# Weight prologue reworked: staging buffers, order of the hi/lo splits, split of the last two expert weights in pieces, and one reordering in the drain steps

A Trainium2 kernel in raw Bass, reviewed for correctness before it was run.

## The reference

~~~python
import numpy as np
import jax
import jax.numpy as jnp
def _softmax(x, axis=-1):
    return jax.nn.softmax(x, axis=axis)
def _gelu(x):
    return jax.nn.gelu(x, approximate=True)
def _silu(x):
    return jax.nn.silu(x)
def _sigmoid(x):
    return jax.nn.sigmoid(x)
def _layernorm(x, axis=-1, eps=1e-05):
    m = jnp.mean(x, axis=axis, keepdims=True)
    v = jnp.var(x, axis=axis, keepdims=True)
    return (x - m) / jnp.sqrt(v + eps)
def _scatter_add(tgt, idx, src, axis=0):
    return tgt.at[idx].add(src)
def _segment_sum(src, seg, n):
    return jax.ops.segment_sum(src, seg, n)
kernel_name = 'mk_seq_preln_d1_jaxref_r2_728c2d'
def setup_inputs(seed: int=0):
    np.random.seed(seed)
    _w = jnp.asarray
    def _L0_attn_setup():
        import jax, jax.numpy as jnp
        import numpy as np
        FP32_EPS = 1.1920929e-07
        def rms_norm(x):
            return x * jax.lax.rsqrt(jnp.mean(x * x, axis=-1, keepdims=True) + FP32_EPS)
        key = jax.random.key(seed)
        k1, k2, k3, k4 = jax.random.split(key, 4)
        n_embd, n_qkv = (512, 512)
        B, T = (4, 4096)
        def casted_init(k, out_f, in_f):
            s = 3.0 ** 0.5 * in_f ** (-0.5)
            return jax.random.uniform(k, (out_f, in_f), jnp.float32, -s, s)
        return {'x': jax.random.normal(k1, (B, T, n_embd), jnp.float32), 'w_qkv': casted_init(k2, 3 * n_qkv, n_embd), 'w_swiglu': casted_init(k3, 2 * n_embd, n_qkv), 'w_out': casted_init(k4, n_embd, n_embd)}
    _L0_attn_in = _L0_attn_setup()
    def _L0_ffn_setup():
        import jax, jax.numpy as jnp
        import numpy as np
        E = 8
        K = 2
        B, S, H = (4, 1024, 512)
        key = jax.random.key(seed)
        k1, k2, k3 = jax.random.split(key, 3)
        hidden_states = jax.random.normal(k1, (B, S, H), dtype=jnp.float32)
        weight = jax.random.normal(k2, (E, H, H), dtype=jnp.float32) * 0.02
        bias = jnp.zeros((E, H), dtype=jnp.float32)
        router_weight = jax.random.normal(k3, (E, H), dtype=jnp.float32) * 0.01
        router_bias = jnp.zeros((E,), dtype=jnp.float32)
        return {'hidden_states': hidden_states, 'weight': weight, 'bias': bias, 'router_weight': router_weight, 'router_bias': router_bias}
    _L0_ffn_in = _L0_ffn_setup()
    _d = {'L0_attn_x': _L0_attn_in['x'], 'L0_attn_w_qkv': _L0_attn_in['w_qkv'], 'L0_attn_w_swiglu': _L0_attn_in['w_swiglu'], 'L0_attn_w_out': _L0_attn_in['w_out'], 'L0_ffn_weight': _L0_ffn_in['weight'], 'L0_ffn_bias': _L0_ffn_in['bias'], 'L0_ffn_router_weight': _L0_ffn_in['router_weight'], 'L0_ffn_router_bias': _L0_ffn_in['router_bias']}
    _x0 = _d['L0_attn_x']
    _d['L0_attn_x'] = jax.random.normal(jax.random.fold_in(jax.random.key(seed), 1), (8, 1024, 512), dtype=_x0.dtype)
    del _x0
    return _d
def reference(L0_attn_x, L0_attn_w_qkv, L0_attn_w_swiglu, L0_attn_w_out, L0_ffn_weight, L0_ffn_bias, L0_ffn_router_weight, L0_ffn_router_bias):
    def _L0_attn_ref(x, w_qkv, w_swiglu, w_out):
        import jax, jax.numpy as jnp
        import numpy as np
        FP32_EPS = 1.1920929e-07
        def rms_norm(x):
            return x * jax.lax.rsqrt(jnp.mean(x * x, axis=-1, keepdims=True) + FP32_EPS)
        qkv = jnp.einsum('btd,ed->bte', rms_norm(x), w_qkv)
        q, k, v = jnp.split(qkv, 3, axis=-1)
        q = rms_norm(q)
        k = rms_norm(k)
        w = jnp.exp(k)
        kv = w * v
        w = jnp.cumsum(w, axis=1)
        kv = jnp.cumsum(kv, axis=1)
        y = kv / (w + 1e-06)
        y = jax.nn.sigmoid(q) * y
        uv = jnp.einsum('bte,fe->btf', y, w_swiglu)
        u, g = jnp.split(uv, 2, axis=-1)
        return x + jnp.einsum('btd,ed->bte', u * jax.nn.silu(g), w_out)
    def _L0_ffn_ref(hidden_states, weight, bias, router_weight, router_bias):
        import jax, jax.numpy as jnp
        import numpy as np
        E = 8
        K = 2
        B, S, H = (4, 1024, 512)
        b, s, h = hidden_states.shape
        flat = hidden_states.reshape(b * s, h)
        logits = flat @ router_weight.T + router_bias
        scores = jax.nn.softmax(logits, axis=-1)
        _, topk_idx = jax.lax.top_k(scores, K)
        y = jnp.einsum('th,ehk->tek', flat, weight) + bias[None]
        sel = jnp.take_along_axis(y, topk_idx[:, :, None], axis=1)
        out = sel.sum(axis=1).reshape(b, s, h)
        return out
    x = L0_attn_x
    x = x + _L0_attn_ref(_layernorm(x, axis=-1), L0_attn_w_qkv, L0_attn_w_swiglu, L0_attn_w_out)
    x = x + _L0_ffn_ref(_layernorm(x, axis=-1), L0_ffn_weight, L0_ffn_bias, L0_ffn_router_weight, L0_ffn_router_bias)
    return x
_drawn_inputs = setup_inputs
def setup_inputs(seed=0):
    import zlib
    import numpy as np
    out = dict(_drawn_inputs(seed))
    spreads = {'L0_ffn_bias': (0.0, 0.1), 'L0_ffn_router_bias': (0.0, 0.1)}
    factors = {'L0_attn_w_qkv': 2.906}
    for name, (base, spread) in spreads.items():
        noise = np.random.default_rng([zlib.crc32(name.encode()), seed]).standard_normal(out[name].shape)
        drawn = base * np.exp(spread * noise) if base else spread * noise
        out[name] = jnp.asarray(drawn.astype(out[name].dtype))
    for name, factor in factors.items():
        out[name] = (out[name] * factor).astype(out[name].dtype)
    return out
~~~

## The kernel before

This version passed the check below.

~~~python
import numpy as np
import concourse.bass as bass
from concourse import mybir
from contextlib import ExitStack
T = 64
H = 512
E = 8
GROUPS = [29, 23, 12]
LN_EPS = 1e-05
RMS_EPS = 1.1920929e-07
Q1 = 1.0 + RMS_EPS
Q0 = LN_EPS * RMS_EPS
MAGIC = 12582912.0
HALF = 0.5 - 1.0 / 256.0
def build_program(nc, x, wq, wk, wv, wu, wg, wo, wm, bm, wr, br, consts, out):
    f32, f32r = mybir.dt.float32, mybir.dt.float32r
    bf16, u32, i32 = mybir.dt.bfloat16, mybir.dt.uint32, mybir.dt.int32
    ALU = mybir.AluOpType
    ACT = mybir.ActivationFunctionType
    AX = mybir.AxisListType
    NG = len(GROUPS)
    G0 = [sum(GROUPS[:g]) for g in range(NG)]
    NTS = [2 * n + E - 1 for n in GROUPS]
    J0 = [sum(NTS[:g]) for g in range(NG)]
    NJ = sum(NTS)
    group_of = [g for g in range(NG) for _ in range(GROUPS[g])]
    tile_group = [g for g in range(NG) for _ in range(NTS[g])]
    xd = x.rearrange("b (t p) h -> (b t) p h", p=128)
    od = out.rearrange("b (t p) h -> (b t) p h", p=128)
    wmv = wm.rearrange("e (k p) n -> e p k n", p=128)
    slots = [wk, wv, wq, wg, wu, wo]
    x1d = nc.dram_tensor("x1_scratch", [T * 128, H], f32).ap()
    x1v = x1d.rearrange("(t p) h -> t p h", p=128)
    x2d = [nc.dram_tensor(f"x2_scratch{g}", [GROUPS[g] * 128, H], f32).ap() for g in range(NG)]
    ysd = [nc.dram_tensor(f"y_scratch{g}", [NTS[g] * 128, H], f32).ap() for g in range(NG)]
    ixd = [nc.dram_tensor(f"index_scratch{g}", [NTS[g] * 128, 1], i32).ap() for g in range(NG)]
    ctx = ExitStack()
    with ctx:
        def sb(name, shape, dt=f32):
            return ctx.enter_context(nc.sbuf_tensor(name, shape, dt))
        def sem(name):
            return ctx.enter_context(nc.semaphore(name))
        R = sb("R", [128, E * 4096], f32r)
        F = sb("F", [128, 6 * 512], f32r)
        B = sb("B", [128, 29 * 512])
        def blk(n, m=1):
            return B[:, n * 512:(n + m) * 512]
        Rf, Ff = R[:, :].bitcast(f32), F[:, :].bitcast(f32)
        X = [blk(0), blk(1), blk(2)]
        XS, WT, KVT, EQT, DD = blk(3), blk(4), blk(5), blk(6), blk(7)
        CW, CKV, TH_, S1 = blk(8), blk(9), blk(10), blk(11)
        XX = [blk(12 + n) for n in range(4)]
        X1 = [blk(16), blk(17)]
        X2 = [blk(18), blk(19)]
        X2T = blk(20)
        ST = [blk(21, 4), blk(25, 4)]
        BB = blk(0, 8)
        XG = [blk(8 + n) for n in range(4)]
        YO = [blk(21 + n) for n in range(3)]
        CX = [blk(24 + n) for n in range(3)]
        CA = [blk(12 + n) for n in range(3)]
        CB = [blk(15 + n) for n in range(3)]
        def fr(n):
            return F[:, n * 512:(n + 1) * 512], Ff[:, n * 512:(n + 1) * 512]
        def w3(slot, part, k, lo=0, n=512):
            at = slot * 4096 + part * 2048 + k * 512 + lo
            return R[:, at:at + n]
        junk = sb("junk", [128, 512], bf16)
        ident = sb("ident", [128, 128])
        ones = sb("ones", [128, 128])
        wrs = sb("wrs", [128, 4, E])
        brc = sb("brc", [E, 1])
        LT = sb("LT", [E, 128])
        revf = sb("revf", [128, E])
        seg = sb("seg", [128, E, max(GROUPS)], bf16)
        zt = sb("zt", [128, max(NTS)], i32)
        tok = sb("tok", [128, max(GROUPS)], i32)
        trib = sb("trib", [128, 128], bf16)
        oneb = sb("oneb", [128, 128], bf16)
        eoff = sb("eoff", [128, max(NTS)])
        mh = sb("mh", [128, 2])
        NSR = 8
        mv = sb("mv", [128, NSR, 2])
        nm = sb("nm", [128, NSR])
        pa = sb("pa", [128, NSR, 2])
        pr = sb("pr", [128, NSR, 2])
        r1 = sb("r1", [128, NSR])
        ss = sb("ss", [128, NSR, 2])
        sa = sb("sa", [128, NSR, 2])
        sr = sb("sr", [128, NSR, 2])
        nq = sb("nq", [128, NSR])
        mv2 = sb("mv2", [128, NSR, 2])
        nm2 = sb("nm2", [128, NSR])
        a2 = sb("a2", [128, NSR])
        pr2 = sb("pr2", [128, NSR])
        bst = sb("bst", [128, 6])
        bst2 = sb("bst2", [128, 6])
        L = sb("L", [128, E, T])
        pos = sb("pos", [128, 2, T], u32)
        pot = sb("pot", [128, 2, T], u32)
        idx = sb("idx", [128, NJ], u32)
        etw = sb("etw", [128, NJ], i32)
        etb = sb("etb", [128, NJ], i32)
        names = ["pK", "pV", "pQ", "pG", "pU", "pO", "pX", "pH"]
        pK, pV, pQ, pG, pU, pO, pX, pH = [
            ctx.enter_context(nc.psum_tensor(n, [128, 512], f32)) for n in names]
        done = {}
        plans = {"V": [], "A": [], "P": [], "E": [], "S": []}
        esem = {k: sem(f"s_{k}") for k in plans}
        count = {k: 0 for k in plans}
        seen = {k: {} for k in plans}
        def add(q, label, i, waits, fn):
            count[q] += 1
            done[label, i] = (esem[q], count[q])
            plans[q].append((waits, fn, esem[q], 1))
        dsem = {}
        def dma(q, label, i, ring, waits, fn, n=1):
            key = (label, i % ring)
            s, c = dsem.get(key, (None, 0))
            if s is None:
                s = sem(f"d_{label}_{i % ring}")
            c += 16 * n
            dsem[key] = (s, c)
            done[label, i] = (s, c)
            plans[q].append((waits, fn, s, 16))
        def play(q, e):
            for waits, fn, s, step in plans[q]:
                for label, i in waits:
                    if i < 0:
                        continue
                    ws, v = done[label, i]
                    if seen[q].get(id(ws), 0) < v:
                        seen[q][id(ws)] = v
                        e.wait_ge(ws, v)
                r = fn(e)
                for ins in (r if isinstance(r, list) else [r]):
                    ins.then_inc(s, step)
        chainsem = sem("s_chain")
        chain = [0]
        def link(e, ins):
            chain[0] += 1
            ins.then_inc(chainsem, 1)
            e.wait_ge(chainsem, chain[0])
        v, a, p, pe = nc.vector, nc.scalar, nc.gpsimd, nc.tensor
        cons = [(ident[:, :], consts["ident"]), (trib[:, :], consts["tri"]), (oneb[:, :], consts["oneb"]),
                (revf[:, :], consts["rev"]), (seg[:, :, :], consts["seg"]), (tok[:, :], consts["tok"]),
                (eoff[:, :], consts["jrow"]),
                (wrs[:, :, :], wr.rearrange("(k p) e -> p k e", p=128)),
                (brc[:, :], br.rearrange("(e a) -> e a", a=1))]
        def load_x(i):
            dma("S", "x", i, 3, [("xs", i - 3), ("xx", i - 3), ("stat", i - 3)],
                lambda e: e.dma_start(X[i % 3], xd[i]))
        def load_w(c, src):
            dma("S", "w", c, 2, [("whi", c - 2), ("wlo", c - 2)],
                lambda e: e.dma_start(ST[c % 2].rearrange("p (k n) -> p k n", k=4), src))
        def split_hi(c, slot, src, waits=()):
            add("A", "whi", c, [("w", c)] + list(waits),
                lambda e: a.activation(R[:, slot * 4096:slot * 4096 + 2048], src, ACT.Copy))
        def split_lo(c, slot, src, q="V"):
            eng = v if q == "V" else p
            add(q, "wlo", c, [("w", c), ("whi", c)],
                lambda e: eng.tensor_tensor(R[:, slot * 4096 + 2048:slot * 4096 + 4096], src,
                                            Rf[:, slot * 4096:slot * 4096 + 2048], ALU.subtract))
        def split_w(c, slot):
            split_hi(c, slot, ST[c % 2])
            split_lo(c, slot, ST[c % 2])
        for c in range(1):
            load_x(c)
        dma("S", "const", 0, 1, [], lambda e: [e.dma_start(o, i_) for o, i_ in cons[:1]], 1)
        load_w(0, slots[0].rearrange("(k p) n -> p k n", p=128))
        load_w(1, slots[1].rearrange("(k p) n -> p k n", p=128))
        load_x(1)
        for c in range(2, 6):
            load_w(c, slots[c].rearrange("(k p) n -> p k n", p=128))
        load_x(2)
        dma("S", "const", 1, 2, [], lambda e: [e.dma_start(o, i_) for o, i_ in cons[1:]], len(cons) - 1)
        load_w(6, wmv[6])
        load_w(7, wmv[7])
        add("V", "mh", 0, [], lambda e: v.memset(mh[:, :], -0.5))
        add("V", "ones", 0, [], lambda e: v.memset(ones[:, :], 1.0))
        add("V", "zt", 0, [], lambda e: v.memset(zt[:, :], 0))
        for g in range(NG):
            dma("S", "ix0", g, NG, [("zt", 0)],
                lambda e, g=g: e.dma_start(ixd[g].rearrange("(p j) o -> p (j o)", p=128), zt[:, 0:NTS[g]]))
        def stat(i):
            r = i % NSR
            def f(e):
                link(e, v.bn_stats(bst[:, :], X[i % 3]))
                link(e, v.bn_aggr(mv[:, r, :], bst[:, :]))
                v.tensor_scalar(nm[:, r:r + 1], mv[:, r, 0:1], -1.0, None, ALU.mult)
                v.tensor_scalar(pa[:, r, 0:1], mv[:, r, 1:2], LN_EPS, None, ALU.add)
                return v.tensor_scalar(pa[:, r, 1:2], mv[:, r, 1:2], Q1, Q0, ALU.mult, ALU.add)
            add("V", "stat", i, [("x", i), ("xs", i - NSR), ("xx", i - NSR)], f)
        def pool_x(i):
            r = i % NSR
            add("P", "pr", i, [("stat", i), ("mh", 0)],
                lambda e: p.tensor_tensor(pr[:, r, :], pa[:, r, :], mh[:, :], ALU.pow))
            add("P", "r1", i, [("pr", i)],
                lambda e: p.tensor_scalar(r1[:, r:r + 1], pr[:, r, 0:1], 1.0, None, ALU.add))
            add("P", "xs", i, [("pr", i), ("x", i), ("XT", i - 1)],
                lambda e: p.tensor_scalar(XS, X[i % 3], nm[:, r:r + 1], pr[:, r, 1:2], ALU.add, ALU.mult))
            add("P", "xx", i, [("r1", i), ("x1", i - 4)],
                lambda e: p.tensor_scalar(XX[i % 4], X[i % 3], nm[:, r:r + 1], r1[:, r:r + 1], ALU.add, ALU.mult))
        def transposes(dst, src):
            for k in range(4):
                ins = pe.transpose(dst[:, k * 128:(k + 1) * 128], src[:, k * 128:(k + 1) * 128], ident[:, :])
            return ins
        held = []
        def pe_x(i):
            add("E", "XT", i, [("const", 0), ("xs", i), ("xl", i - 1), ("lg", i - 6), ("lt", i - 5)] + held,
                lambda e: transposes(pX, XS))
        def xh(i):
            add("A", "xh", i, [("XT", i), ("Qm", i - 1)], lambda e: a.activation(fr(0)[0], pX[:, :], ACT.Copy))
        def xl(i):
            add("V", "xl", i, [("xh", i), ("Qm", i - 1)],
                lambda e: v.tensor_tensor(fr(1)[0], pX[:, :], fr(0)[1], ALU.subtract))
        def token_mm(bank, slot, hi, lo):
            for k in range(4):
                th, tl = hi[:, k * 128:(k + 1) * 128], lo[:, k * 128:(k + 1) * 128]
                pe.matmul(bank[:, :], th, w3(slot, 0, k), start=(k == 0), stop=False)
                pe.matmul(bank[:, :], th, w3(slot, 1, k), start=False, stop=False)
                ins = pe.matmul(bank[:, :], tl, w3(slot, 0, k), start=False, stop=(k == 3))
            return ins
        def qkv(i):
            for label, bank, slot, free in (("Km", pK, 0, "scw"), ("Vm", pV, 1, "sckv"), ("Qm", pQ, 2, "den")):
                add("E", label, i, [("xh", i), ("xl", i), (free, i - 1), ("whi", slot), ("wlo", slot)],
                    lambda e, bank=bank, slot=slot: token_mm(bank, slot, fr(0)[0], fr(1)[0]))
        def sq(i, j):
            r = i % NSR
            add("A", f"sq{j}", i, [("Km" if j == 0 else "Qm", i), (f"ra{j}", i - NSR)],
                lambda e: a.activation(junk[:, :], (pK if j == 0 else pQ)[:, :], ACT.Square,
                                       accum_out=ss[:, r, j:j + 1]))
        def rms(i, j):
            r = i % NSR
            add("P", f"ra{j}", i, [(f"sq{j}", i)],
                lambda e: p.tensor_scalar(sa[:, r, j:j + 1], ss[:, r, j:j + 1], 1.0 / H, RMS_EPS, ALU.mult, ALU.add))
            add("P", f"rr{j}", i, [(f"ra{j}", i), ("expk", i - NSR), ("mh", 0)],
                lambda e: p.tensor_tensor(sr[:, r, j:j + 1], sa[:, r, j:j + 1], mh[:, 0:1], ALU.pow))
            if j:
                add("P", "nq", i, [("rr1", i), ("expq", i - NSR)],
                    lambda e: p.tensor_scalar(nq[:, r:r + 1], sr[:, r, 1:2], -1.0, None, ALU.mult))
        def expk(i):
            r = i % NSR
            add("A", "expk", i, [("rr0", i), ("TW", i - 1), ("kv", i - 1)],
                lambda e: a.activation(WT, pK[:, :], ACT.Exp, scale=sr[:, r, 0:1]))
        def expq(i):
            r = i % NSR
            add("A", "expq", i, [("nq", i), ("TQ", i - 1)],
                lambda e: a.activation(EQT, pQ[:, :], ACT.Exp, scale=nq[:, r:r + 1]))
        def kv(i):
            add("V", "kv", i, [("expk", i), ("Vm", i), ("TKV", i - 1)],
                lambda e: v.tensor_tensor(KVT, WT, pV[:, :], ALU.mult))
        def tr(i):
            add("E", "TW", i, [("expk", i)], lambda e: transposes(pK, WT))
            add("E", "TKV", i, [("kv", i)], lambda e: transposes(pV, KVT))
            add("E", "TQ", i, [("expq", i)], lambda e: transposes(pQ, EQT))
        def scan(i):
            for label, t_, bank, buf, init, war in (("scw", "TW", pK, CW, 1e-06, "den"), ("sckv", "TKV", pV, CKV, 0.0, "y")):
                def f(e, bank=bank, buf=buf, init=init):
                    for k in range(4):
                        first = init if i % 8 == 0 else buf[:, k * 128 + 127:k * 128 + 128]
                        ins = v.tensor_tensor_scan(buf[:, k * 128:(k + 1) * 128], ones[:, :],
                                                   bank[:, k * 128:(k + 1) * 128], first, ALU.mult, ALU.add)
                    return ins
                add("V", label, i, [(t_, i), ("ones", 0), (label, i - 1), (war, i - 1)], f)
        def y_chain(i):
            add("V", "den", i, [("TQ", i), ("scw", i), ("yl", i - 1), ("yh", i - 1)],
                lambda e: v.scalar_tensor_tensor(out=DD, in0=pQ[:, :], scalar=1.0, in1=CW, op0=ALU.add, op1=ALU.mult))
            add("V", "rec", i, [("den", i)], lambda e: v.reciprocal(DD, DD))
            add("V", "y", i, [("rec", i), ("sckv", i)], lambda e: v.tensor_tensor(DD, DD, CKV, ALU.mult))
        def yh(i):
            add("A", "yh", i, [("y", i), ("Um", i - 1)], lambda e: a.activation(fr(2)[0], DD, ACT.Copy))
        def yl(i):
            add("P", "yl", i, [("y", i), ("yh", i), ("Um", i - 1)],
                lambda e: p.tensor_tensor(fr(3)[0], DD, fr(2)[1], ALU.subtract))
        def gm(i):
            add("E", "Gm", i, [("yh", i), ("yl", i), ("s1", i - 1), ("th", i - 1), ("whi", 3), ("wlo", 3)],
                lambda e: token_mm(pG, 3, fr(2)[0], fr(3)[0]))
        def um(i):
            add("E", "Um", i, [("h", i - 1), ("whi", 4), ("wlo", 4)],
                lambda e: token_mm(pU, 4, fr(2)[0], fr(3)[0]))
        def th(i):
            add("A", "th", i, [("Gm", i), ("s1", i - 1)], lambda e: a.activation(TH_, pG[:, :], ACT.Tanh, scale=0.5))
        def hc(i):
            add("V", "s1", i, [("th", i), ("HT", i - 1)],
                lambda e: v.scalar_tensor_tensor(out=S1, in0=TH_, scalar=1.0, in1=pG[:, :], op0=ALU.add, op1=ALU.mult))
            add("V", "h", i, [("s1", i), ("Um", i)],
                lambda e: v.scalar_tensor_tensor(out=S1, in0=S1, scalar=0.5, in1=pU[:, :], op0=ALU.mult, op1=ALU.mult))
        def pe_h(i):
            add("E", "HT", i, [("h", i), ("hl", i - 1), ("x2t", i - 2)], lambda e: transposes(pH, S1))
        def hh(i):
            add("A", "hh", i, [("HT", i), ("Om", i - 1)], lambda e: a.activation(fr(4)[0], pH[:, :], ACT.Copy))
        def hl(i):
            add("V", "hl", i, [("hh", i), ("Om", i - 1)],
                lambda e: v.tensor_tensor(fr(5)[0], pH[:, :], fr(4)[1], ALU.subtract))
        def om(i):
            add("E", "Om", i, [("hh", i), ("hl", i), ("x1", i - 1), ("whi", 5), ("wlo", 5)],
                lambda e: token_mm(pO, 5, fr(4)[0], fr(5)[0]))
        def x1(i):
            r = i % NSR
            add("V", "x1", i, [("Om", i), ("xx", i), ("x1st", i - 2), ("x2n", i - 2)],
                lambda e: v.scalar_tensor_tensor(out=X1[i % 2], in0=XX[i % 4], scalar=nm[:, r:r + 1], in1=pO[:, :],
                                                 op0=ALU.subtract, op1=ALU.add))
            def f(e):
                link(e, v.bn_stats(bst2[:, :], X1[i % 2]))
                link(e, v.bn_aggr(mv2[:, r, :], bst2[:, :]))
                v.tensor_scalar(nm2[:, r:r + 1], mv2[:, r, 0:1], -1.0, None, ALU.mult)
                return v.tensor_scalar(a2[:, r:r + 1], mv2[:, r, 1:2], LN_EPS, None, ALU.add)
            add("V", "ln", i, [("x1", i), ("x2n", i - NSR)], f)
        def x2n(i):
            r = i % NSR
            add("P", "pr2", i, [("ln", i)],
                lambda e: p.tensor_tensor(pr2[:, r:r + 1], a2[:, r:r + 1], mh[:, 0:1], ALU.pow))
            add("P", "x2n", i, [("pr2", i), ("x2st", i - 2), ("XR", i - 2)],
                lambda e: p.tensor_scalar(X2[i % 2], X1[i % 2], nm2[:, r:r + 1], pr2[:, r:r + 1], ALU.add, ALU.mult))
        def store(i):
            dma("S", "x1st", i, 2, [("x1", i)], lambda e: e.dma_start(x1v[i], X1[i % 2]))
            g = group_of[i]
            at = (i - G0[g]) * 128
            dma("S", "x2st", i, 2, [("x2n", i)], lambda e: e.dma_start(x2d[g][at:at + 128, :], X2[i % 2]))
        def pe_r(i):
            add("E", "XR", i, [("x2n", i), ("hl", min(i + 1, T - 1)), ("x2t", i - 1)], lambda e: transposes(pH, X2[i % 2]))
        def x2t(i):
            add("A", "x2t", i, [("XR", i), ("LG", i - 1)], lambda e: a.activation(X2T, pH[:, :], ACT.Copy))
        def pe_lg(i):
            def f(e):
                for k in range(4):
                    ins = pe.matmul(pX[0:E, 0:128], wrs[:, k, :], X2T[:, k * 128:(k + 1) * 128], start=(k == 0), stop=(k == 3))
                return ins
            add("E", "LG", i, [("x2t", i), ("xl", min(i + 4, T - 1)), ("const", 1), ("lg", i - 1)], f)
        def lt(i):
            add("A", "lt", i, [("LG", i), ("const", 1), ("LTT", i - 1)],
                lambda e: a.activation(LT[:, :], pX[0:E, 0:128], ACT.Identity, bias=brc[:, 0:1]))
        def pe_lt(i):
            add("E", "LTT", i, [("lt", i), ("xl", min(i + 5, T - 1))],
                lambda e: pe.transpose(pX[:, 256:256 + E], LT[:, :], ident[0:E, 0:E]))
        def lg(i):
            add("V", "lg", i, [("LTT", i)], lambda e: v.tensor_copy(L[:, :, i], pX[:, 256:256 + E]))
        side, cursor = [], [0, -1]
        def pop(m=1):
            for _ in range(m):
                if not side or side[0].__name__ == "rank_mm":
                    return
                side.pop(0)()
        def route(g):
            n, t0, nt, j0 = GROUPS[g], G0[g], NTS[g], J0[g]
            last = t0 + n - 1
            base = 21 if g < NG - 1 else 12
            m = E * n
            def tmp(k, w=m):
                at = (base + k // 2) * 512 + (k % 2) * 256
                return B[:, at:at + w]
            def en(ap):
                return ap.rearrange("p (e t) -> p e t", e=E)
            LL = L[:, :, t0:t0 + n]
            t1, M1, L2, M2, rk, inc, exc, hi = [tmp(k) for k in range(8)]
            Mb = tmp(8).bitcast(bf16)[:, 0:m]
            tot = tmp(9)
            small = tmp(10, 256)
            mx, k1 = small[:, 0:n], small[:, 32:32 + n]
            hs, ls = small[:, 64:64 + n], small[:, 96:96 + n]
            ps = small[:, 128:128 + n]
            cnt, ntl, end, beg = [small[:, 160 + 8 * k:168 + 8 * k] for k in range(4)]
            ejs = B[:, (base + 6) * 512:(base + 6) * 512 + nt * E]
            waits = [("lg", last), ("wlo", 7), ("whi", 7), ("const", 1)]
            if g == NG - 1:
                waits += [("x1", last), ("x1st", last), ("x1st", last - 1), ("x2st", last), ("x2st", last - 1),
                          ("XR", last), ("x2n", last)]
            steps = [0]
            def go(fn, extra=(), label=None):
                n_ = steps[0]
                steps[0] += 1
                w = ([(f"rt{g}", n_ - 1)] if n_ else waits) + list(extra)
                def put():
                    add("V", f"rt{g}", n_, w, fn)
                    if label:
                        done[label, g] = done[f"rt{g}", n_]
                side.append(put)
            revb = revf[:, :].unsqueeze(2).broadcast_to([128, E, n])
            def pick(Ls, M):
                go(lambda e: v.tensor_reduce(mx, Ls.rearrange("p e t -> p t e"), AX.X, ALU.max))
                go(lambda e: v.tensor_tensor(en(t1), Ls, mx.unsqueeze(1).broadcast_to([128, E, n]), ALU.is_equal))
                go(lambda e: v.tensor_tensor(en(t1), en(t1), revb, ALU.mult))
                go(lambda e: v.tensor_reduce(k1, en(t1).rearrange("p e t -> p t e"), AX.X, ALU.max))
                go(lambda e: v.tensor_tensor(en(M), revb, k1.unsqueeze(1).broadcast_to([128, E, n]), ALU.is_equal))
            def floor_(dst, src, mul, extra):
                go(lambda e: v.tensor_scalar(dst, src, mul, extra, ALU.mult, ALU.add))
                go(lambda e: v.tensor_scalar(dst, dst, MAGIC, MAGIC, ALU.add, ALU.subtract))
            pick(LL, M1)
            go(lambda e: v.scalar_tensor_tensor(out=en(L2), in0=en(M1), scalar=-3.0e38, in1=LL, op0=ALU.mult, op1=ALU.add))
            pick(en(L2), M2)
            go(lambda e: v.tensor_tensor(Mb, M1, M2, ALU.add), label="rm")
            def rank_mm():
                def f(e):
                    pe.matmul(pX[:, 0:m], trib[:, :], Mb, start=True, stop=True)
                    return pe.matmul(pX[:, 256:256 + m], oneb[:, :], Mb, start=True, stop=True)
                add("E", "RM", g, [("rm", g), ("lg", min(cursor[0] - 4, T - 1)), ("lt", min(cursor[0] - 3, T - 1)), ("xl", min(cursor[0] + 1, T - 1))], f)
                if g < NG - 1:
                    held.append(("rk", g))
            side.append(rank_mm)
            go(lambda e: v.tensor_copy(en(tmp(12)), seg[:, :, 0:n]))
            go(lambda e: v.tensor_copy(rk, pX[:, 0:m]), [("RM", g)])
            go(lambda e: v.tensor_copy(tot, pX[:, 256:256 + m]), label="rk")
            go(lambda e: v.tensor_tensor_scan(inc, tmp(12), tot, 0.0, ALU.mult, ALU.add))
            go(lambda e: v.tensor_tensor(exc, inc, tot, ALU.subtract))
            go(lambda e: v.tensor_tensor(rk, rk, exc, ALU.add))
            go(lambda e: v.tensor_copy(cnt, en(inc)[:, :, n - 1]))
            floor_(ntl, cnt, 1.0 / 128, 127.0 / 128 - HALF)
            go(lambda e: v.tensor_tensor_scan(end, ones[:, 0:E], ntl, 0.0, ALU.mult, ALU.add))
            go(lambda e: v.tensor_tensor(beg, end, ntl, ALU.subtract))
            go(lambda e: v.tensor_scalar(beg, beg, 128.0, None, ALU.mult))
            go(lambda e: v.tensor_tensor(en(hi), en(rk), beg.unsqueeze(2).broadcast_to([128, E, n]), ALU.add))
            for s_, M in ((0, M1), (1, M2)):
                go(lambda e, M=M: v.tensor_tensor(t1, M, hi, ALU.mult))
                go(lambda e: v.tensor_reduce(ps, en(t1).rearrange("p e t -> p t e"), AX.X, ALU.add))
                go(lambda e, s_=s_: v.tensor_copy(pos[:, s_, t0:t0 + n], ps))
                floor_(hs, ps, 1.0 / 128, -HALF)
                go(lambda e: v.tensor_scalar(hs, hs, float(1 - 128 * nt), None, ALU.mult))
                go(lambda e: v.scalar_tensor_tensor(out=ls, in0=ps, scalar=float(nt), in1=hs, op0=ALU.mult, op1=ALU.add))
                go(lambda e, s_=s_: v.tensor_copy(pot[:, s_, t0:t0 + n], ls))
            ej = ejs.rearrange("p (j e) -> p j e", e=E)
            col = tmp(9)[:, 0:nt]
            go(lambda e: v.tensor_tensor(ej, eoff[:, 0:nt].unsqueeze(2).broadcast_to([128, nt, E]),
                                         end.unsqueeze(1).broadcast_to([128, nt, E]), ALU.is_ge))
            go(lambda e: v.tensor_reduce(col, ej, AX.X, ALU.add))
            go(lambda e: v.tensor_scalar(col, col, float(E - 1), None, ALU.min))
            go(lambda e: v.tensor_scalar(etb[:, j0:j0 + nt], col, 512.0, None, ALU.mult))
            go(lambda e: v.tensor_scalar(etw[:, j0:j0 + nt], col, 4096.0, None, ALU.mult), label="pos")
            def scat(t, s):
                return lambda e: p.indirect_dma_start(
                    ixd[g], bass.IndirectOffsetOnAxis(ap=pot[:, s, t0 + t:t0 + t + 1], axis=0), tok[:, t:t + 1], None)
            def start_scatters():
                for t in range(n):
                    for s in (0, 1):
                        scatters.append((g, lambda c=t * 2 + s, fn=scat(t, s): dma(
                            "P", f"scat{g}", c, 1, [("pos", g), ("ix0", g), ("const", 1)], fn)))
                scatters.append((g, load_index))
            side.append(start_scatters)
            def load_index():
                dma("S", "ixl", g, 1, [(f"scat{g}", 2 * n - 1)], lambda e: e.dma_start(
                    idx[:, j0:j0 + nt].bitcast(i32), ixd[g].rearrange("(p j) o -> p (j o)", p=128)))
        scatters = []
        def scatter_some(m):
            for _ in range(min(m, len(scatters))):
                scatters.pop(0)[1]()
        stat(0)
        pool_x(0)
        split_w(0, 0)
        pe_x(0)
        xh(0)
        xl(0)
        stat(1)
        pool_x(1)
        for c in range(1, 6):
            split_w(c, c)
        ends = [G0[g] + GROUPS[g] - 1 for g in range(NG)]
        stage = [ST[0], ST[1], blk(0, 4), ST[0], blk(0, 4), ST[1]]
        freed = [("Km", T - 1), ("Vm", T - 1), ("Qm", T - 1), ("Gm", T - 1), ("Um", T - 1), ("Om", T - 1)]
        before = [None, None, None, 0, 2, 1]
        def load_e(n):
            w = [("whi", 6), ("wlo", 6), ("whi", 7), ("wlo", 7)] + [("pos", g) for g in range(NG - 1)]
            if n == 2:
                w = [("xx", T - 1), ("xs", T - 1), ("stat", T - 1), ("XT", T - 1)]
            if before[n] is not None:
                w = [("whi", 8 + before[n]), ("wlo", 8 + before[n])]
            dma("S", "e", n, E, w, lambda e: e.dma_start(stage[n].rearrange("p (k n) -> p k n", k=4), wmv[n]))
            done["w", 8 + n] = done["e", n]
        def e_hi(n):
            split_hi(8 + n, n, stage[n], [freed[n]])
        def e_lo(n, q="V"):
            split_lo(8 + n, n, stage[n], q)
        for i in range(T):
            cursor[0] = i
            def at(fn, j, *more):
                if 0 <= j < T:
                    fn(j, *more)
            def vec(fn, j):
                at(fn, j)
                if 0 <= j < T and cursor[1] < i:
                    pop()
            at(pe_h, i - 2)
            at(qkv, i)
            at(pe_x, i + 1)
            at(om, i - 2)
            at(pe_r, i - 3)
            at(gm, i - 1)
            at(pe_lt, i - 4)
            at(um, i - 1)
            at(pe_lg, i - 3)
            at(tr, i)
            if side and side[0].__name__ == "rank_mm":
                side.pop(0)()
                cursor[1] = i
            at(hh, i - 2)
            at(sq, i, 0)
            at(expk, i)
            at(yh, i - 1)
            at(sq, i, 1)
            at(expq, i)
            at(xh, i + 1)
            at(x2t, i - 3)
            at(th, i - 1)
            if i == T - 1:
                e_hi(0)
                e_hi(1)
            at(lt, i - 3)
            vec(scan, i - 1)
            vec(y_chain, i - 1)
            vec(hl, i - 2)
            vec(stat, i + 2)
            vec(kv, i)
            vec(xl, i + 1)
            vec(x1, i - 2)
            vec(lg, i - 4)
            vec(hc, i - 1)
            at(rms, i, 0)
            at(yl, i - 1)
            at(rms, i, 1)
            at(pool_x, i + 2)
            at(x2n, i - 2)
            at(load_x, i + 3)
            if i == T - 1:
                load_e(2)
            at(store, i - 2)
            if i == 2:
                split_w(6, 6)
                split_w(7, 7)
            if i == T - 2:
                load_e(0)
                load_e(1)
            if i < T - 1:
                scatter_some(6)
            if i - 4 in ends:
                route(ends.index(i - 4))
        TA = [pG, pU]
        YB = [pK, pV]
        def gather(J):
            g = tile_group[J]
            w = [("ixl", g), ("GT", J - 4)]
            if J < 4:
                w += [[("den", T - 1)], [("y", T - 1)], [("s1", T - 1)], [("HT", T - 1)]][J]
            if J in J0:
                w += [("x2st", ends[g] - 1), ("x2st", ends[g])]
            dma("P", "g", J, 4, w, lambda e: p.indirect_dma_start(
                XG[J % 4], None, x2d[g], bass.IndirectOffsetOnAxis(ap=idx[:, J:J + 1], axis=0)))
        def gt(J):
            w = [("g", J), ("gl", J - 2)]
            if J < 2:
                w += [("h", T - 1), ("th", T - 1)]
            add("E", "GT", J, w, lambda e: transposes(TA[J % 2], XG[J % 4]))
        def gh(J):
            w = [("GT", J), ("MM", J - 2)]
            if J < 2:
                w += [("Om", T - 1), ("Um", T - 1), ("Qm", T - 1)]
            add("A", "gh", J, w, lambda e: a.activation(fr(2 * (J % 2))[0], TA[J % 2][:, :], ACT.Copy))
        def gl(J):
            add("V", "gl", J, [("gh", J), ("MM", J - 2)],
                lambda e: v.tensor_tensor(fr(2 * (J % 2) + 1)[0], TA[J % 2][:, :], fr(2 * (J % 2))[1], ALU.subtract))
        def mm(J):
            w = [("gh", J), ("gl", J), ("ya", J - 2), ("pos", tile_group[J])]
            if J < 2:
                w += [("whi", c) for c in range(6, 14)] + [("wlo", c) for c in range(6, 14)] + [("y", T - 1), ("sckv", T - 1)]
            def f(e):
                r = e.value_load(etw[0:1, J:J + 1], min_val=0, max_val=(E - 1) * 4096)
                hi, lo = fr(2 * (J % 2))[0], fr(2 * (J % 2) + 1)[0]
                bank = YB[J % 2]
                for k in range(4):
                    wh = R[:, bass.ds(r + k * 512, 512)]
                    pe.matmul(bank[:, :], hi[:, k * 128:(k + 1) * 128], wh, start=(k == 0), stop=False)
                    pe.matmul(bank[:, :], lo[:, k * 128:(k + 1) * 128], wh, start=False, stop=False)
                    wl = R[:, bass.ds(r + (2048 + k * 512), 512)]
                    ins = pe.matmul(bank[:, :], hi[:, k * 128:(k + 1) * 128], wl, start=False, stop=(k == 3))
                return ins
            add("E", "MM", J, w, f)
        def ya(J):
            w = [("MM", J), ("yst", J - 3), ("bb", 0), ("bb", 1), ("pos", tile_group[J])]
            if J < 3:
                w += [("whi", 13), ("wlo", 13)]
            def f(e):
                r = e.value_load(etb[0:1, J:J + 1], min_val=0, max_val=(E - 1) * 512)
                return v.tensor_tensor(YO[J % 3], YB[J % 2][:, :], BB[:, bass.ds(r, 512)], ALU.add)
            add("V", "ya", J, w, f)
        def yst(J):
            g = tile_group[J]
            at = (J - J0[g]) * 128
            dma("S", "yst", J, 3, [("ya", J)], lambda e: e.dma_start(ysd[g][at:at + 128, :], YO[J % 3]))
        def comb_load(t):
            g = group_of[t]
            w = [("c1", t - 3), ("whi", 13), ("wlo", 13), ("x1st", T - 1), ("x1st", T - 2)]
            dma("S", "cx", t, 3, w + [("ost", t - 3)], lambda e: e.dma_start(CX[t % 3], x1v[t]))
            last = J0[g] + NTS[g] - 1
            for lab, s, buf in (("ca", 0, CA), ("cb", 1, CB)):
                dma("P", lab, t, 3, [("c2", t - 3), ("pos", NG - 1)] + [("yst", last - k) for k in range(3)],
                    lambda e, s=s, buf=buf: p.indirect_dma_start(
                        buf[t % 3], None, ysd[g], bass.IndirectOffsetOnAxis(ap=pos[:, s, t:t + 1], axis=0)))
        def comb(t):
            add("V", "c1", t, [("cx", t), ("ca", t)], lambda e: v.tensor_tensor(CX[t % 3], CX[t % 3], CA[t % 3], ALU.add))
            add("V", "c2", t, [("c1", t), ("cb", t)], lambda e: v.tensor_tensor(CX[t % 3], CX[t % 3], CB[t % 3], ALU.add))
        def ost(t):
            dma("S", "ost", t, 3, [("c2", t)], lambda e: e.dma_start(od[t], CX[t % 3]))
        behind = {J: [] for J in range(NJ)}
        for g in range(NG - 1):
            first, width = J0[g + 1] + 3, NTS[g + 1] - 4
            for n in range(GROUPS[g]):
                behind[first + n * width // GROUPS[g]].append(G0[g] + n)
        def bias(n):
            w = [[("wlo", 12), ("whi", 12)], [("kv", T - 1), ("TW", T - 1), ("TKV", T - 1), ("TQ", T - 1), ("yh", T - 1), ("yl", T - 1)]][n]
            dma("S", "bb", n, 2, w, lambda e: e.dma_start(
                BB[:, n * 2048:(n + 1) * 2048].rearrange("p (e n) -> p e n", e=4),
                bm[4 * n:4 * n + 4, :].rearrange("(a e) n -> a e n", a=1).broadcast_to([128, 4, H])))
        def moe_in(J):
            gt(J)
            gh(J)
            gl(J)
        Z = T - 1
        for step in ((pe_h, Z - 1), (om, Z - 1), (pe_r, Z - 2), (pe_lt, Z - 3), (pe_lg, Z - 2), (gm, Z), (um, Z), (pe_lt, Z - 2),
                     (pe_h, Z),
                     (hh, Z - 1), (e_hi, 2), (x2t, Z - 2), (lt, Z - 2), (yh, Z), (th, Z), (e_hi, 3), (hh, Z),
                     (scan, Z), (hl, Z - 1), (lg, Z - 3), (y_chain, Z), (x1, Z - 1), (e_lo, 1), (hc, Z), (lg, Z - 2), (hl, Z),
                     (e_lo, 0, "P"), (e_lo, 2, "P"), (yl, Z), (gather, 0), (gather, 1), (x2n, Z - 1), (gather, 2), (gather, 3),
                     (load_e, 3), (load_e, 4), (load_e, 5), (bias, 0), (bias, 1), (store, Z - 1),
                     (moe_in, 0), (moe_in, 1), (om, Z), (pe_r, Z - 1), (e_hi, 4), (x2t, Z - 1), (e_hi, 5),
                     (e_lo, 3), (e_lo, 4), (x1, Z), (e_lo, 5), (pe_lg, Z - 1), (lt, Z - 1), (x2n, Z), (store, Z)):
            step[0](*step[1:])
        between = {0: ((pe_r, Z), (pe_lt, Z - 1), (x2t, Z), (lg, Z - 1)), 1: ((pe_lg, Z), (lt, Z)),
                   2: ((pe_lt, Z), (lg, Z), (route, NG - 1))}
        waiting = []
        for J in range(NJ):
            if 1 < J + 1 < NJ:
                moe_in(J + 1)
            mm(J)
            for step in between.get(J, ()):
                step[0](*step[1:])
            if side and side[0].__name__ == "rank_mm":
                side.pop(0)()
            pop(2)
            for t in [t for at_, t in waiting if at_ + 2 <= J]:
                comb(t)
                ost(t)
            waiting = [(at_, t) for at_, t in waiting if at_ + 2 > J]
            ya(J)
            yst(J)
            if J + 4 < NJ:
                gather(J + 4)
            scatter_some(1)
            for t in behind[J]:
                comb_load(t)
                waiting.append((J, t))
        for _, t in waiting:
            comb(t)
            ost(t)
        tail = list(range(G0[NG - 1], T))
        for n, t in enumerate(tail):
            comb_load(t)
            if n >= 2:
                comb(tail[n - 2])
                ost(tail[n - 2])
        for t in tail[-2:]:
            comb(t)
            ost(t)
        final = [done["ost", t] for t in (T - 3, T - 2, T - 1)]
        block = ctx.enter_context(nc.Block())
        @block.sync
        def _(e):
            play("S", e)
            for s, c in final:
                e.wait_ge(s, c)
        @block.gpsimd
        def _(e):
            play("P", e)
        @block.scalar
        def _(e):
            play("A", e)
        @block.vector
        def _(e):
            play("V", e)
        @block.tensor
        def _(e):
            play("E", e)
def kernel(**inputs):
    import concourse.bacc as bacc
    from concourse.bass_utils import run_bass_kernel_spmd
    nc = bacc.Bacc("TRN2", target_bir_lowering=False, num_devices=1)
    arrays, aps = {}, {}
    def give(name, a):
        a = np.ascontiguousarray(a)
        arrays[name] = a
        aps[name] = nc.dram_tensor(name, a.shape, mybir.dt.from_np(a.dtype), kind="ExternalInput").ap()
        return aps[name]
    wqkv = np.asarray(inputs["L0_attn_w_qkv"])
    wsw = np.asarray(inputs["L0_attn_w_swiglu"])
    bf = mybir.dt.np(mybir.dt.bfloat16)
    gm, ntm = max(GROUPS), 2 * max(GROUPS) + E - 1
    ar = np.arange(128)
    seg = np.ones((128, E, gm), np.float32)
    seg[:, :, 0] = 0
    consts = {
        "ident": give("c_ident", np.eye(128, dtype=np.float32)),
        "tri": give("c_tri", (ar[:, None] < ar[None, :]).astype(bf)),
        "oneb": give("c_one", np.ones((128, 128), bf)),
        "rev": give("c_rev", np.tile(np.arange(E, 0, -1, dtype=np.float32), (128, 1))),
        "seg": give("c_seg", seg.astype(bf)),
        "tok": give("c_tok", (ar[:, None] + 128 * np.arange(gm)[None, :]).astype(np.int32)),
        "jrow": give("c_jrow", np.tile(np.arange(ntm, dtype=np.float32), (128, 1))),
    }
    x = give("in_x", inputs["L0_attn_x"])
    wq, wk, wv = [give(f"in_w{n}", wqkv[i * H:(i + 1) * H].T) for i, n in enumerate("qkv")]
    wu, wg = [give(f"in_w{n}", wsw[i * H:(i + 1) * H].T) for i, n in enumerate("ug")]
    wo = give("in_wo", np.asarray(inputs["L0_attn_w_out"]).T)
    wm = give("in_wm", inputs["L0_ffn_weight"])
    bm = give("in_bm", inputs["L0_ffn_bias"])
    wr = give("in_wr", np.asarray(inputs["L0_ffn_router_weight"]).T)
    br = give("in_br", inputs["L0_ffn_router_bias"])
    out = nc.dram_tensor("out_0_dram", (8, 1024, H), mybir.dt.float32, kind="ExternalOutput").ap()
    build_program(nc, x, wq, wk, wv, wu, wg, wo, wm, bm, wr, br, consts, out)
    r = run_bass_kernel_spmd(nc, [arrays], core_ids=[0])
    return r.results[0]["out_0_dram"]
~~~

## The change

The change shortens the start of the kernel. Four weight matrices are now fetched without waiting for a staging buffer, because weights 2 and 3 land in blocks that the pipeline does not use yet. Only the K, V and Q weights are split before the first tile, and the other three are split behind tile 0's work. The low halves of expert weights 6 and 7 are computed in 512-column pieces that fill gaps in the vector queue, and in the drain the last `y_chain` moves ahead of a logits copy.

~~~diff
--- before.py
+++ after.py
@@ -149,34 +149,36 @@
                 (brc[:, :], br.rearrange("(e a) -> e a", a=1))]
         def load_x(i):
             dma("S", "x", i, 3, [("xs", i - 3), ("xx", i - 3), ("stat", i - 3)],
                 lambda e: e.dma_start(X[i % 3], xd[i]))
-        def load_w(c, src):
-            dma("S", "w", c, 2, [("whi", c - 2), ("wlo", c - 2)],
-                lambda e: e.dma_start(ST[c % 2].rearrange("p (k n) -> p k n", k=4), src))
+        home = [ST[0], ST[1], blk(16, 4), blk(8, 4), ST[0], ST[1], ST[0], ST[1]]
+        prior = [None, None, None, None, 0, 1, 4, 5]
+        def load_w(c):
+            src = slots[c].rearrange("(k p) n -> p k n", p=128) if c < 6 else wmv[c]
+            dma("S", "w", c, E, [("whi", prior[c]), ("wlo", prior[c])] if c > 3 else [],
+                lambda e: e.dma_start(home[c].rearrange("p (k n) -> p k n", k=4), src))
         def split_hi(c, slot, src, waits=()):
             add("A", "whi", c, [("w", c)] + list(waits),
                 lambda e: a.activation(R[:, slot * 4096:slot * 4096 + 2048], src, ACT.Copy))
         def split_lo(c, slot, src, q="V"):
             eng = v if q == "V" else p
             add(q, "wlo", c, [("w", c), ("whi", c)],
                 lambda e: eng.tensor_tensor(R[:, slot * 4096 + 2048:slot * 4096 + 4096], src,
                                             Rf[:, slot * 4096:slot * 4096 + 2048], ALU.subtract))
-        def split_w(c, slot):
-            split_hi(c, slot, ST[c % 2])
-            split_lo(c, slot, ST[c % 2])
-        for c in range(1):
-            load_x(c)
-        dma("S", "const", 0, 1, [], lambda e: [e.dma_start(o, i_) for o, i_ in cons[:1]], 1)
-        load_w(0, slots[0].rearrange("(k p) n -> p k n", p=128))
-        load_w(1, slots[1].rearrange("(k p) n -> p k n", p=128))
+        def split_w(c):
+            split_hi(c, c, home[c])
+            split_lo(c, c, home[c])
+        load_x(0)
+        dma("S", "const", 0, 2, [], lambda e: e.dma_start(*cons[0]))
+        for c in (0, 1):
+            load_w(c)
         load_x(1)
-        for c in range(2, 6):
-            load_w(c, slots[c].rearrange("(k p) n -> p k n", p=128))
+        for c in (2, 3, 4, 5):
+            load_w(c)
         load_x(2)
         dma("S", "const", 1, 2, [], lambda e: [e.dma_start(o, i_) for o, i_ in cons[1:]], len(cons) - 1)
-        load_w(6, wmv[6])
-        load_w(7, wmv[7])
+        load_w(6)
+        load_w(7)
         add("V", "mh", 0, [], lambda e: v.memset(mh[:, :], -0.5))
         add("V", "ones", 0, [], lambda e: v.memset(ones[:, :], 1.0))
         add("V", "zt", 0, [], lambda e: v.memset(zt[:, :], 0))
         for g in range(NG):
@@ -444,16 +446,16 @@
             for _ in range(min(m, len(scatters))):
                 scatters.pop(0)[1]()
         stat(0)
         pool_x(0)
-        split_w(0, 0)
+        split_w(0)
         pe_x(0)
         xh(0)
         xl(0)
         stat(1)
         pool_x(1)
-        for c in range(1, 6):
-            split_w(c, c)
+        split_w(1)
+        split_w(2)
         ends = [G0[g] + GROUPS[g] - 1 for g in range(NG)]
         stage = [ST[0], ST[1], blk(0, 4), ST[0], blk(0, 4), ST[1]]
         freed = [("Km", T - 1), ("Vm", T - 1), ("Qm", T - 1), ("Gm", T - 1), ("Um", T - 1), ("Om", T - 1)]
         before = [None, None, None, 0, 2, 1]
@@ -468,8 +470,14 @@
         def e_hi(n):
             split_hi(8 + n, n, stage[n], [freed[n]])
         def e_lo(n, q="V"):
             split_lo(8 + n, n, stage[n], q)
+        def lo_piece(c, k):
+            at = c * 4096 + k * 512
+            add("V", "lo_piece", c * 4 + k, [("w", c), ("whi", c)],
+                lambda e: v.tensor_tensor(R[:, at + 2048:at + 2560], home[c][:, k * 512:(k + 1) * 512],
+                                          Rf[:, at:at + 512], ALU.subtract))
+            done["wlo", c] = done["lo_piece", c * 4 + k]
         for i in range(T):
             cursor[0] = i
             def at(fn, j, *more):
                 if 0 <= j < T:
@@ -503,8 +511,11 @@
             if i == T - 1:
                 e_hi(0)
                 e_hi(1)
             at(lt, i - 3)
+            if i == 0:
+                for c in (3, 4, 5):
+                    split_hi(c, c, home[c])
             vec(scan, i - 1)
             vec(y_chain, i - 1)
             vec(hl, i - 2)
             vec(stat, i + 2)
@@ -512,8 +523,11 @@
             vec(xl, i + 1)
             vec(x1, i - 2)
             vec(lg, i - 4)
             vec(hc, i - 1)
+            if i == 0:
+                for c in (3, 4, 5):
+                    split_lo(c, c, home[c])
             at(rms, i, 0)
             at(yl, i - 1)
             at(rms, i, 1)
             at(pool_x, i + 2)
@@ -521,11 +535,12 @@
             at(load_x, i + 3)
             if i == T - 1:
                 load_e(2)
             at(store, i - 2)
-            if i == 2:
-                split_w(6, 6)
-                split_w(7, 7)
+            if i in (3, 4):
+                split_hi(i + 3, i + 3, home[i + 3])
+                for k in range(4):
+                    side.append(lambda c=i + 3, k=k: lo_piece(c, k))
             if i == T - 2:
                 load_e(0)
                 load_e(1)
             if i < T - 1:
@@ -615,9 +630,9 @@
         Z = T - 1
         for step in ((pe_h, Z - 1), (om, Z - 1), (pe_r, Z - 2), (pe_lt, Z - 3), (pe_lg, Z - 2), (gm, Z), (um, Z), (pe_lt, Z - 2),
                      (pe_h, Z),
                      (hh, Z - 1), (e_hi, 2), (x2t, Z - 2), (lt, Z - 2), (yh, Z), (th, Z), (e_hi, 3), (hh, Z),
-                     (scan, Z), (hl, Z - 1), (lg, Z - 3), (y_chain, Z), (x1, Z - 1), (e_lo, 1), (hc, Z), (lg, Z - 2), (hl, Z),
+                     (scan, Z), (hl, Z - 1), (y_chain, Z), (lg, Z - 3), (x1, Z - 1), (e_lo, 1), (hc, Z), (lg, Z - 2), (hl, Z),
                      (e_lo, 0, "P"), (e_lo, 2, "P"), (yl, Z), (gather, 0), (gather, 1), (x2n, Z - 1), (gather, 2), (gather, 3),
                      (load_e, 3), (load_e, 4), (load_e, 5), (bias, 0), (bias, 1), (store, Z - 1),
                      (moe_in, 0), (moe_in, 1), (om, Z), (pe_r, Z - 1), (e_hi, 4), (x2t, Z - 1), (e_hi, 5),
                      (e_lo, 3), (e_lo, 4), (x1, Z), (e_lo, 5), (pe_lg, Z - 1), (lt, Z - 1), (x2n, Z), (store, Z)):
~~~

## The check

The check is the build for the chip, then a run in the instruction-level simulator with its race detector on. The run must end, and the outputs must be finite and agree with the reference within bounds. The ways it can end:

A. it passes
B. a data race: two accesses to the same memory (SBUF, PSUM or DRAM) that nothing orders, a PSUM bank conflict among them
C. a semaphore race: a wait that different increments can meet, or an increment or clear that is not ordered with a wait and can change what the wait sees
D. deadlock or hang: instructions wait on each other for ever, whether the build finds the cycle, the simulator stops, or the run times out
E. NaN or inf turns up in an output or on the way
F. wrong values: finite, but they differ from the reference by more than the check allows
G. a read of memory that was never written or still holds another tile's data, or an access out of bounds
H. the build refuses the kernel: no space, an operand or instruction that the hardware rules do not allow, or a check of the builder such as low-precision accumulation
I. the chip stops the program with an error

## The review, before the run

**Borrowed staging blocks (highest risk).** `home[2] = blk(16, 4)` covers X1[0], X1[1], X2[0] and X2[1]. `home[3] = blk(8, 4)` covers CW, CKV, TH_ and S1. XX (12–15), X2T (20) and ST (21–28) do not overlap them.

- X1: first written by `x1(0)` on Vector in trip 2. `wlo 2` is earlier in the same queue and has waited for `w 2` and `whi 2`. Several self-waits lie between, such as `rec(0)` on `den(0)`.
- X2: first written by `x2n(0)` on GpSimd, through `pr2` → `ln(0)` → Vector's count. That count includes `wlo 2`.
- TH_: `th(0)` on Scalar waits for `Gm 0`, and `gm` waits for `("whi", 3), ("wlo", 3)`. It is ordered after both readers.
- S1: `s1(0)` waits for `th(0)`, so it is ordered too.
- CW and CKV: `scw(0)` and `sckv(0)` in trip 1 overwrite what `wlo 3` read in trip 0. Both sides are Vector. Vector has itself waited for `w 3` and `whi 3`, so the DMA and the Scalar reader are closed. What remains is a write after read in one in-order queue, with `wlo 4` and `wlo 5` between and no self-wait. Neither `TW 0` nor `TKV 0` implies `wlo 3`. The Trainium skill's VectorE page warns about same-engine read-after-write; this is the opposite direction, and the engine is strict FIFO. This is the place that deserves the least trust.

**ST reuse.** `prior = [None, None, None, None, 0, 1, 4, 5]` matches `home`. ST[0] holds 0, 4, 6 and ST[1] holds 1, 5, 7. Each reload waits for both `whi` and `wlo` of the earlier tenant. `load_e(0)` and `load_e(1)` still wait for `whi`/`wlo` 6 and 7, and so does the first step of `route`.

**Semaphores.** "w" now has ring 8, so each load owns a semaphore that reaches 16 once. `const` 0 and 1 keep separate keys. Six more semaphores bring the total to about 60.

**Deadlock, sync queue.** The order is x0, const0, w0, w1, x1, w2, w3, w4 (after `wlo 0`), w5 (after `wlo 1`), x2, const1, w6 (after `wlo 4`), w7 (after `wlo 5`), ix0, x3.
- `stat(2)` in trip 0 needs x2, which needs only `wlo 1` from the prologue.
- `stat(3)` in trip 1 needs x3, behind w7, which needs `wlo 5`. That sits at the end of Vector's trip 0.
- `whi 3..5` follow `xh(1)` on Scalar, and `wlo 3..5` follow `xl(1)` on Vector. Nothing in trip 0 needs slots 3–5. `Gm(0)` and `Um(0)` come in trip 1 and `Om(0)` in trip 2.

**Pieces for 6 and 7.** `whi 6` is queued at the end of trip 3. The four pieces are popped in trip 4 after `scan`, `y_chain`, `hl` and `stat`. Weight 7 goes the same way one trip later.
- `whi 6` sits behind `lt(0)`, which needs `LG(0)`, which needs `xl(4)` from trip 3. There is no cycle.
- The lambdas bind `c` and `k` by default arguments, and their `__name__` is not `rank_mm`.
- Piece k writes `at + 2048 : at + 2560` from `home[c]` columns k·512 and hi columns `at : at + 512`. The four pieces cover the old 2048 columns exactly.
- `done["wlo", c]` is overwritten up to k = 3 and is read only at `play` time, so waiters see the last piece.
- The side list is empty again long before `route(0)` at trip 32.

**Drain reorder.** `y_chain(Z)` now precedes `lg(Z-3)`. `LG(Z-2)` on PE waits for `lg(Z-3)`, with `Gm(Z)` behind it. `den(Z)` needs only `TQ(Z)`, `scw(Z)`, `yl(Z-1)` and `yh(Z-1)`, all queued before that point. There is no cycle. Bank pX keeps its order, because `LG(Z-2)` still waits for the copy.

**Numerics, shapes, initialisation.** The hi/lo arithmetic and operand dtypes are unchanged. Scans start from an immediate at `i % 8 == 0`, so stale weights in CW or CKV are never read. Sources and layouts of the loads are unchanged.

Chances: A 86%, B 7%, C 1%, D 2%, E 0.5%, F 1.5%, G 1%, H 0.5%, I 0.5%.

Forecast: A

## The result

The version failed with a data race.

~~~text
RaceCondition: Single-core race (core 0)
WRITE(B) without proper synchronization with prior op READ(B) which is DVE instruction #25, but this WRITE is only synchronized with DVE instructions through #19.
Prior Instruction I-6011 : DVE TensorTensor wait:S[s_A]>=10 out=[dt.float32r@R_set+14336:[[32768, 128], [1, 2048]]] in=[dt.float32@B_set+4096:[[14848, 128], [1, 2048]], dt.float32@R_set+12288:[[32768, 128], [1, 2048]]] op=AluOpType.subtract  update:S[s_V]++1
Current Instruction I-6020 : DVE TensorScalarPtr wait:S[s_V]>=2 out=[dt.float32@B_set+4096:[[14848, 128], [1, 128]]] in=[dt.float32@ones_set:[[128, 128], [1, 128]], 0.000001, dt.float32@pK_set:[[512, 128], [1, 128]]] op0=AluOpType.mult reverse0=False op1=AluOpType.add reverse1=False apply_transpose=False is_tensor_scalar_addr=False is_scalar_tensor_tensor=True is_tensor_tensor_scan=True negate_second_output=False 
~~~

## The repair

A later version passed the same check. Against the failing version:

~~~diff
--- before.py
+++ after.py
@@ -164,6 +164,8 @@
             add(q, "wlo", c, [("w", c), ("whi", c)],
                 lambda e: eng.tensor_tensor(R[:, slot * 4096 + 2048:slot * 4096 + 4096], src,
                                             Rf[:, slot * 4096:slot * 4096 + 2048], ALU.subtract))
+        def staged(i, c):
+            return [("whi", c), ("wlo", c)] if i < 2 else []
         def split_w(c):
             split_hi(c, c, home[c])
             split_lo(c, c, home[c])
@@ -264,7 +266,7 @@
                         ins = v.tensor_tensor_scan(buf[:, k * 128:(k + 1) * 128], ones[:, :],
                                                    bank[:, k * 128:(k + 1) * 128], first, ALU.mult, ALU.add)
                     return ins
-                add("V", label, i, [(t_, i), ("ones", 0), (label, i - 1), (war, i - 1)], f)
+                add("V", label, i, [(t_, i), ("ones", 0), (label, i - 1), (war, i - 1)] + staged(i, 3), f)
         def y_chain(i):
             add("V", "den", i, [("TQ", i), ("scw", i), ("yl", i - 1), ("yh", i - 1)],
                 lambda e: v.scalar_tensor_tensor(out=DD, in0=pQ[:, :], scalar=1.0, in1=CW, op0=ALU.add, op1=ALU.mult))
@@ -282,9 +284,9 @@
             add("E", "Um", i, [("h", i - 1), ("whi", 4), ("wlo", 4)],
                 lambda e: token_mm(pU, 4, fr(2)[0], fr(3)[0]))
         def th(i):
-            add("A", "th", i, [("Gm", i), ("s1", i - 1)], lambda e: a.activation(TH_, pG[:, :], ACT.Tanh, scale=0.5))
+            add("A", "th", i, [("Gm", i), ("s1", i - 1)] + staged(i, 3), lambda e: a.activation(TH_, pG[:, :], ACT.Tanh, scale=0.5))
         def hc(i):
-            add("V", "s1", i, [("th", i), ("HT", i - 1)],
+            add("V", "s1", i, [("th", i), ("HT", i - 1)] + staged(i, 3),
                 lambda e: v.scalar_tensor_tensor(out=S1, in0=TH_, scalar=1.0, in1=pG[:, :], op0=ALU.add, op1=ALU.mult))
             add("V", "h", i, [("s1", i), ("Um", i)],
                 lambda e: v.scalar_tensor_tensor(out=S1, in0=S1, scalar=0.5, in1=pU[:, :], op0=ALU.mult, op1=ALU.mult))
@@ -300,7 +302,7 @@
                 lambda e: token_mm(pO, 5, fr(4)[0], fr(5)[0]))
         def x1(i):
             r = i % NSR
-            add("V", "x1", i, [("Om", i), ("xx", i), ("x1st", i - 2), ("x2n", i - 2)],
+            add("V", "x1", i, [("Om", i), ("xx", i), ("x1st", i - 2), ("x2n", i - 2)] + staged(i, 2),
                 lambda e: v.scalar_tensor_tensor(out=X1[i % 2], in0=XX[i % 4], scalar=nm[:, r:r + 1], in1=pO[:, :],
                                                  op0=ALU.subtract, op1=ALU.add))
             def f(e):
~~~

## Which parts matter

Each of these was run through the same check:

- only the part of the repair at lines 167 to 167 (from `def split_w(c):`) of the failing version: failed with a data race, as before
- the repair without its part at lines 267 to 267 (from `add("V", label, i, [(t_, i), ("ones", 0), (label, i - 1), (war, i - 1)`) of the failing version: failed with a data race, as before
- the repair without its part at lines 285 to 287 (from `add("A", "th", i, [("Gm", i), ("s1", i - 1)], lambda e: a.activation(T`) of the failing version: passed the check
- the repair without its part at lines 303 to 303 (from `add("V", "x1", i, [("Om", i), ("xx", i), ("x1st", i - 2), ("x2n", i - `) of the failing version: passed the check

## Why

**The fault.** The change stages weight 3 in `home[3] = blk(8, 4)`, the bytes of CW, CKV, TH_ and S1. In trip 0 the new `split_lo(c, c, home[c])` for c = 3 makes Vector read all four blocks. In trip 1 `scan(0)` makes Vector write CW and CKV. The scan's wait list was left as `[(t_, i), ("ones", 0), (label, i - 1), (war, i - 1)]`. At i = 0 the last two entries are skipped, because their index is negative. Only `TW 0` (or `TKV 0`) and `ones` remain, and neither covers `wlo 3`.

**Reading the message.** `R_set+14336` is 3·4096 + 2048, the low half of slot 3. `B_set+4096` is block 8. The prior read is therefore `wlo 3`. Its wait `S[s_A]>=10` fits: whi 0, xh 0, whi 1, whi 2, sq0, expk, sq1, expq and xh 1 are Scalar's first nine increments, and `whi 3` is the tenth. The writer has `is_tensor_tensor_scan=True`, 128 columns and the init 0.000001, so it is the k = 0 scan of `scw(0)`. Its `S[s_V]>=2` is the wait on `ones`, Vector's second increment.

**The two numbers.** Count Vector instructions from 1:
- mh, ones and zt are #1–3, and `stat(0)` is #4–8.
- `wlo 0` is #9, `xl(0)` is #10, and `stat(1)` is #11–15.
- `wlo 1` is #16 and `wlo 2` is #17.
- In trip 0, `stat(2)` is #18–22, `kv(0)` is #23 and `xl(1)` is #24.
- `wlo 3` is #25, and `wlo 4` and `wlo 5` are #26–27.

Vector's last self-wait before `scw(0)` is the second `link` in `stat(2)`, after `bn_aggr`, which is #19. The route through `TW 0` is no better. Before it, PE has waited on Vector for at most `wlo 2`, #17. So the write is "only synchronized with DVE instructions through #19", six short of #25. `scan(0)` heads Vector's trip 1, before `stat(3)`, so no later `link` helps.

**What repairs it.** Adding `staged(i, 3)` to the scan makes `scw(0)` wait for `wlo 3`, Vector's increment 13, before it writes. `play` then drops the same wait for `sckv(0)` as already seen, and the `whi 3` wait too, since `wlo 3` itself had waited for it. This is a real wait on the reader's completion, so it creates the missing order and does not merely silence the check.

The runs agree. The repair without the scan line still races. The helper alone, unused, still races.

**What is not needed.** The repair passes without the `th`/`s1` lines and passes without the `x1` line. `th(0)` already waits for `Gm 0`, which waits for `whi 3` and `wlo 3`, and `s1(0)` waits for `th(0)`. `x1(0)` writes bytes read by `wlo 2`, which is #17 and lies inside the #19 already covered. Removing both parts at once was not run. Nor was the smallest form that the code supports, `("wlo", 3)` added to the scan's waits alone. At i = 1 the scan's extra wait is redundant.

The tool reported one race. By the same reading `sckv(0)` on block 9 would have raced too, since `TKV 0` reaches only `kv(0)`, #23, but no message shows it.

## On a chip

Harm on a chip is not expected, though nothing shown tests it. The Trainium skill's VectorE page measures stale data only for a read after a write between consecutive instructions, and says one intervening Vector instruction removes it. Here the direction is write after read, in an engine the TensorE page calls strict FIFO, with `wlo 4` and `wlo 5` in between.

## The review in hindsight

The review found the exact pair, named it as the least trusted place, and then forecast A with 7% on B. Its statement "What remains is a write after read in one in-order queue, with `wlo 4` and `wlo 5` between and no self-wait" was right. The step that went wrong is the answer to it, "this is the opposite direction, and the engine is strict FIFO". Nothing the review cites shows that the race detector accepts queue order as order. That argument concerns the chip, while the check was the detector.

The code itself spoke against the assumption. The scan's `(war, i - 1)` names `den` and `y`, both Vector instructions that read what a Vector scan will overwrite. The passing kernel thus waits for a same-engine write after read in the very line the review was examining. Having written "Neither `TW 0` nor `TKV 0` implies `wlo 3`", the review could have found Vector's last self-wait, the `link` at #19, and compared it with #25.

Its closures of X1, X2, TH_ and S1 hold up: the runs without the repair lines for X1 and for TH_ and S1 pass, and the repair adds no line for X2.

## What to carry to other kernels

When a buffer is lent to a new early use, find the first later writer of each block and list what that writer's waits cover; waits on index i - 1 vanish at the first trip. On Vector, this race detector did not accept program order alone for a write after a read. For a same-engine pair on Vector, locate the self-wait or explicit drain before the writer that reaches furthest, and check whether it, or a wait that comes back through another engine, reaches the reader's number. A wait list that already names same-engine readers is a sign that new readers must be added to it.
